# A change to a kernel

A Trainium2 kernel in raw Bass. Each change is traced through the code before it is run; then its result is given, and at the end why.

## The inputs

From the reference program:

~~~python
kernel_name = 'mk_rec_standalone_d1_rec_r8_6376e6'
_drawn_inputs = setup_inputs
def setup_inputs(seed: int=0):
    np.random.seed(seed)
    _w = jnp.asarray
    def _rec_inputs():
        import jax
        import jax.numpy as jnp
        _rk = jax.random.key(seed)
        r_x = -0.00103678 + 1.00048 * jax.random.normal(jax.random.fold_in(_rk, 1), (512, 40, 16), jnp.float32)
        return r_x
    r_x = _rec_inputs()
    def _L0_rec_setup():
        import jax, jax.numpy as jnp
        import numpy as np
        B, M, D = (256, 40, 16)
        LAYERS = [128, 128, 128]
        key = jax.random.key(seed)
        ks = jax.random.split(key, 8)
        s = 0.05
        x = jax.random.normal(ks[0], (B, M, D), jnp.float32)
        w0 = jax.random.normal(ks[1], (128, M * M), jnp.float32) * s
        b0 = jax.random.normal(ks[2], (128,), jnp.float32) * s
        w1 = jax.random.normal(ks[3], (128, 64 * M), jnp.float32) * s
        b1 = jax.random.normal(ks[4], (128,), jnp.float32) * s
        w2 = jax.random.normal(ks[5], (128, 64 * M), jnp.float32) * s
        b2 = jax.random.normal(ks[6], (128,), jnp.float32) * s
        wl = jax.random.normal(ks[7], (1, 64 * 3), jnp.float32) * s
        return {'x': x, 'w0': w0, 'b0': b0, 'w1': w1, 'b1': b1, 'w2': w2, 'b2': b2, 'wl': wl}
    _L0_rec_all = _L0_rec_setup()
    _L0_rec_in = {k: v for k, v in _L0_rec_all.items() if k in ('w0', 'b0', 'w1', 'b1', 'w2', 'b2', 'wl')}
    del _L0_rec_all
    return {'r_x': r_x, 'L0_rec_w0': _L0_rec_in['w0'], 'L0_rec_b0': _L0_rec_in['b0'], 'L0_rec_w1': _L0_rec_in['w1'], 'L0_rec_b1': _L0_rec_in['b1'], 'L0_rec_w2': _L0_rec_in['w2'], 'L0_rec_b2': _L0_rec_in['b2'], 'L0_rec_wl': _L0_rec_in['wl']}
def setup_inputs(seed=0):
    import zlib
    import numpy as np
    out = dict(_drawn_inputs(seed))
    spreads = {}
    factors = {'L0_rec_b2': 8.0}
    for name, (base, spread) in spreads.items():
        noise = np.random.default_rng([zlib.crc32(name.encode()), seed]).standard_normal(out[name].shape)
        drawn = base * np.exp(spread * noise) if base else spread * noise
        out[name] = jnp.asarray(drawn.astype(out[name].dtype))
    for name, factor in factors.items():
        out[name] = (out[name] * factor).astype(out[name].dtype)
    return out
~~~

## The kernel

This version passes the check below.

~~~python
import concourse.bass as bass
from concourse import mybir
from contextlib import ExitStack
B, M, D = 512, 40, 16
N = B * D
O = 128
H = O // 2
CHUNK = 1024
CHUNKS = N // CHUNK
BANK = 512
HALVES = CHUNK // BANK
CB = CHUNK // D
SHIFTS = M // 2 + 1
SPT = 3
T0 = SHIFTS // SPT
P0 = M * SPT
COPIES = 8
XROWS = M + SHIFTS - 1
T1 = M // 2
GT = 4
GROUPS = T1 // GT
ZT = 2
ZSLOTS = 4
I0 = (T0 + ZT - 1) // ZT
I1 = T1 // ZT
GI = GT // ZT
FIRST = I0 + I1
STEP = I0 + 2 * I1
MARK = 4
def cin_kernel(nc, x, x8, w0a, w0b, w1, w2, bias, wl, out):
    fp32 = mybir.dt.float32
    ALU = mybir.AluOpType
    RELU = mybir.ActivationFunctionType.Relu
    AX = mybir.AxisListType.X
    ctx = ExitStack()
    with ctx:
        def sb(name, shape):
            return ctx.enter_context(nc.sbuf_tensor(name, shape, fp32))
        def pb(name, shape):
            return ctx.enter_context(nc.psum_tensor(name, shape, fp32))
        def sem(name):
            return ctx.enter_context(nc.semaphore(name))
        w0a_sb = sb("w0a_sb", [P0, T0, O])
        w0b_sb = sb("w0b_sb", [P0, T0, O])
        w0_sb = sb("w0_sb", [P0, T0, O])
        w1_sb = sb("w1_sb", [128, T1, O])
        w2_sb = sb("w2_sb", [128, T1, H])
        bias_sb = sb("bias_sb", [128, 3])
        wl_sb = sb("wl_sb", [128, 2])
        own = sb("own", [P0, CHUNK])
        shifted = sb("shifted", [P0, T0, CHUNK])
        fields = sb("fields", [128, T1, CHUNK])
        z = sb("z", [128, ZSLOTS, ZT, CHUNK])
        direct01 = sb("direct01", [128, CHUNK])
        direct2 = sb("direct2", [128, BANK])
        feat01 = sb("feat01", [128, B])
        feat2 = sb("feat2", [H, B])
        y_sb = sb("y_sb", [1, B])
        acc0 = pb("acc0", [128, CHUNK])
        acc1 = pb("acc1", [128, CHUNK])
        acc2 = pb("acc2", [128, BANK])
        y_ps = pb("y_ps", [1, B])
        w0_here = sem("w0_here")
        w1_here = sem("w1_here")
        w2_here = sem("w2_here")
        small_here = sem("small_here")
        w0_summed = sem("w0_summed")
        own_here = sem("own_here")
        shifted_here = [sem(f"shifted_here{k}") for k in range(I0)]
        fields_here = [sem(f"fields_here{g}") for g in range(GROUPS)]
        z_made = sem("z_made")
        z_used = sem("z_used")
        acc2_read = sem("acc2_read")
        direct0_out = sem("direct0_out")
        direct1_out = sem("direct1_out")
        prev0_made = sem("prev0_made")
        prev1_made = sem("prev1_made")
        copy_made = sem("copy_made")
        feat01_done = sem("feat01_done")
        feat2_done = sem("feat2_done")
        y_done = sem("y_done")
        y_copied = sem("y_copied")
        y_stored = sem("y_stored")
        def tiles0(k):
            return ZT * k, min(ZT * (k + 1), T0)
        block = ctx.enter_context(nc.Block())
        @block.sync
        def _(sp):
            def load_own(c):
                src = bass.AP(x.tensor, x.offset + c * CHUNK, [[N, M], [0, SPT], [1, CHUNK]])
                sp.dma_start(own[:, :], src).then_inc(own_here, 16)
            def load_shifted(c, k):
                a, b = tiles0(k)
                for t in range(a, b):
                    src = bass.AP(x.tensor, x.offset + SPT * t * N + c * CHUNK, [[N, M], [N, SPT], [1, CHUNK]])
                    sp.dma_start(shifted[:, t, :], src).then_inc(shifted_here[k], 16)
            def load_fields(c, g):
                for j in range(GT * g, GT * (g + 1)):
                    src = bass.AP(x8.tensor, x8.offset + 2 * j * COPIES * N + c * CHUNK,
                                  [[N, 2 * COPIES], [0, H // COPIES], [1, CHUNK]])
                    sp.dma_start(fields[:, j, :], src).then_inc(fields_here[g], 16)
            load_own(0)
            load_shifted(0, 0)
            sp.dma_start(w0a_sb[:], w0a).then_inc(w0_here, 16)
            sp.dma_start(w0b_sb[:], w0b).then_inc(w0_here, 16)
            for k in range(1, I0):
                load_shifted(0, k)
            sp.dma_start(bias_sb[:], bias).then_inc(small_here, 16)
            sp.dma_start(wl_sb[:], wl).then_inc(small_here, 16)
            load_fields(0, 0)
            sp.dma_start(w1_sb[:], w1).then_inc(w1_here, 16)
            for g in range(1, GROUPS):
                load_fields(0, g)
            sp.dma_start(w2_sb[:], w2).then_inc(w2_here, 16)
            sp.wait_ge(z_made, I0)
            load_own(1)
            for k in range(I0):
                load_shifted(1, k)
            def turn(c, shifted_too):
                base = FIRST + STEP * c
                if shifted_too:
                    sp.wait_ge(z_made, base + I0)
                    load_own(c + 2)
                    for k in range(I0):
                        load_shifted(c + 2, k)
                for g in range(GROUPS):
                    sp.wait_ge(z_made, base + I0 + GI * (g + 1))
                    load_fields(c + 1, g)
            with sp.Fori(0, CHUNKS - 2) as c:
                turn(c, True)
            turn(CHUNKS - 2, False)
            sp.wait_ge(y_copied, 1)
            sp.dma_start(out, y_sb[0:1, :]).then_inc(y_stored, 16)
            sp.wait_ge(y_stored, 16)
        @block.vector
        def _(dve):
            def slot_free(n, slot_wait):
                if slot_wait:
                    dve.wait_ge(z_used, n - ZSLOTS + 1)
            def products0(c, n, slot, slot_wait=True):
                for k in range(I0):
                    a, b = tiles0(k)
                    if k == 0:
                        dve.wait_ge(own_here, 16 * (c + 1))
                    dve.wait_ge(shifted_here[k], 16 * (b - a) * (c + 1))
                    slot_free(n + k, slot_wait)
                    nc.vector.tensor_tensor(
                        z[0:P0, (slot + k) % ZSLOTS, 0:b - a, :], shifted[:, a:b, :],
                        own[:, None, :].to_broadcast([P0, b - a, CHUNK]), ALU.mult).then_inc(z_made, 1)
            def products12(n, slot, prev, k):
                slot_free(n + k, True)
                nc.vector.tensor_tensor(
                    z[:, (slot + k) % ZSLOTS, :, :],
                    prev[:, None, :].to_broadcast([128, ZT, CHUNK]),
                    fields[:, ZT * k:ZT * (k + 1), :], ALU.mult).then_inc(z_made, 1)
            def layer1(c, n, slot, sum2):
                dve.wait_ge(prev0_made, c + 1)
                for k in range(I1):
                    if k == MARK and sum2:
                        feature2(c - 1)
                    if k % GI == 0:
                        dve.wait_ge(fields_here[k // GI], 16 * GT * (c + 1))
                    products12(n, slot, acc0, k)
            def layer2(c, n, slot):
                dve.wait_ge(prev1_made, c + 1)
                for k in range(I1):
                    products12(n, slot, acc1, k)
            def feature01(c):
                dve.wait_ge(direct0_out, c + 1)
                dve.wait_ge(direct1_out, c + 1)
                nc.vector.tensor_reduce(feat01[:, bass.ds(c * CB, CB)],
                                        direct01[:, :].rearrange("p (b d) -> p b d", d=D),
                                        AX, ALU.add).then_inc(feat01_done, 1)
            def feature2(c):
                dve.wait_ge(acc2_read, c + 1)
                for i in range(HALVES):
                    nc.vector.tensor_reduce(feat2[:, bass.ds(c * CB + i * (CB // 2), CB // 2)],
                                            direct2[H * i:H * (i + 1), :].rearrange("p (b d) -> p b d", d=D),
                                            AX, ALU.add).then_inc(feat2_done, 1)
            dve.wait_ge(w0_here, 32)
            nc.vector.tensor_tensor(w0_sb[:], w0a_sb[:], w0b_sb[:], ALU.add).then_inc(w0_summed, 1)
            products0(0, 0, 0, slot_wait=False)
            layer1(0, I0, I0 % ZSLOTS, False)
            s = FIRST % ZSLOTS
            with dve.Fori(0, CHUNKS - 1) as c:
                n = FIRST + STEP * c
                products0(c + 1, n, s)
                feature01(c)
                layer2(c, n + I0, s + I0)
                layer1(c + 1, n + I0 + I1, s + I0 + I1, True)
            c = CHUNKS - 1
            feature01(c)
            layer2(c, FIRST + STEP * c, s)
            feature2(c)
            dve.wait_ge(y_done, 1)
            nc.vector.tensor_copy(y_sb[0:1, :], y_ps[0:1, :]).then_inc(y_copied, 1)
        @block.scalar
        def _(act):
            def evacuate(c, used, layer, acc, direct_out, prev_made):
                act.wait_ge(z_used, used)
                nc.scalar.activation(direct01[H * layer:H * (layer + 1), :], acc[H:O, :], RELU,
                                     bias=bias_sb[H:O, layer:layer + 1]).then_inc(direct_out, 1)
                act.wait_ge(direct_out, c + 1)
                nc.scalar.activation(acc[H:O, :], acc[0:H, :], RELU,
                                     bias=bias_sb[0:H, layer:layer + 1]).then_inc(copy_made, 1)
                act.wait_ge(copy_made, 2 * c + layer + 1)
                nc.scalar.activation(acc[0:H, :], acc[0:H, :], RELU,
                                     bias=bias_sb[0:H, layer:layer + 1]).then_inc(prev_made, 1)
            def evacuate2(c, used):
                act.wait_ge(z_used, used)
                nc.scalar.activation(direct2[:, :], acc2[:, :], RELU, bias=bias_sb[:, 2:3]).then_inc(acc2_read, 1)
            act.wait_ge(small_here, 32)
            evacuate(0, I0, 0, acc0, direct0_out, prev0_made)
            evacuate(0, FIRST, 1, acc1, direct1_out, prev1_made)
            with act.Fori(0, CHUNKS - 1) as c:
                n = FIRST + STEP * c
                act.wait_ge(feat01_done, c + 1)
                evacuate(c + 1, n + I0, 0, acc0, direct0_out, prev0_made)
                evacuate2(c, n + I0 + I1)
                evacuate(c + 1, n + STEP, 1, acc1, direct1_out, prev1_made)
            evacuate2(CHUNKS - 1, FIRST + STEP * (CHUNKS - 1) + I1)
        @block.tensor
        def _(pe):
            def layer0(n, slot):
                for k in range(I0):
                    a, b = tiles0(k)
                    pe.wait_ge(z_made, n + k + 1)
                    for t in range(a, b):
                        for h in range(HALVES):
                            last = nc.tensor.matmul(acc0[:, BANK * h:BANK * (h + 1)], w0_sb[:, t, :],
                                                    z[0:P0, (slot + k) % ZSLOTS, t - a, BANK * h:BANK * (h + 1)],
                                                    start=t == 0, stop=t == T0 - 1)
                    last.then_inc(z_used, 1)
            def layer1(n, slot):
                for k in range(I1):
                    pe.wait_ge(z_made, n + k + 1)
                    for t in range(ZT * k, ZT * (k + 1)):
                        for h in range(HALVES):
                            last = nc.tensor.matmul(acc1[:, BANK * h:BANK * (h + 1)], w1_sb[:, t, :],
                                                    z[:, (slot + k) % ZSLOTS, t % ZT, BANK * h:BANK * (h + 1)],
                                                    start=t == 0, stop=t == T1 - 1)
                    last.then_inc(z_used, 1)
            def layer2(n, slot):
                for k in range(I1):
                    pe.wait_ge(z_made, n + k + 1)
                    for t in range(ZT * k, ZT * (k + 1)):
                        for h in range(HALVES):
                            last = nc.tensor.matmul(acc2[H * h:H * (h + 1), :], w2_sb[:, t, :],
                                                    z[:, (slot + k) % ZSLOTS, t % ZT, BANK * h:BANK * (h + 1)],
                                                    start=t == 0, stop=t == T1 - 1)
                    last.then_inc(z_used, 1)
            pe.wait_ge(w0_summed, 1)
            layer0(0, 0)
            pe.wait_ge(w1_here, 16)
            layer1(I0, I0 % ZSLOTS)
            pe.wait_ge(w2_here, 16)
            s = FIRST % ZSLOTS
            with pe.Fori(0, CHUNKS - 1) as c:
                n = FIRST + STEP * c
                layer0(n, s)
                layer2(n + I0, s + I0)
                layer1(n + I0 + I1, s + I0 + I1)
            c = CHUNKS - 1
            layer2(FIRST + STEP * c, s)
            pe.wait_ge(feat01_done, CHUNKS)
            pe.wait_ge(feat2_done, HALVES * CHUNKS)
            nc.tensor.matmul(y_ps[0:1, :], wl_sb[:, 0:1], feat01[:, :], start=True, stop=False)
            nc.tensor.matmul(y_ps[0:1, :], wl_sb[0:H, 1:2], feat2[:, :], start=False, stop=True).then_inc(y_done, 1)
def kernel(r_x, L0_rec_w0, L0_rec_b0, L0_rec_w1, L0_rec_b1, L0_rec_w2, L0_rec_b2, L0_rec_wl):
    import numpy as np
    import concourse.bacc as bacc
    from concourse.bass_utils import run_bass_kernel_spmd
    fp32 = mybir.dt.float32
    xt = np.ascontiguousarray(np.asarray(r_x).transpose(1, 0, 2)).reshape(M, N)
    w0 = np.asarray(L0_rec_w0).reshape(O, M, M)
    m, t, i = np.meshgrid(np.arange(M), np.arange(T0), np.arange(SPT), indexing="ij")
    shift = SPT * t + i
    other = (m + shift) % M
    a = w0[:, m, other].transpose(1, 3, 2, 0)
    b = w0[:, other, m].transpose(1, 3, 2, 0)
    single = ((shift == 0) | (shift == M // 2)).transpose(0, 2, 1)
    b = np.where(single[..., None], np.zeros_like(b), b)
    def rows12(w):
        return np.asarray(w).reshape(O, H, T1, 2).transpose(3, 1, 2, 0).reshape(128, T1, O)
    b0, b1, b2 = (np.asarray(v) for v in (L0_rec_b0, L0_rec_b1, L0_rec_b2))
    wl = np.asarray(L0_rec_wl)[0]
    arrays = {
        "x": np.concatenate([xt, xt], 0)[:XROWS],
        "x8": np.repeat(xt, COPIES, 0),
        "w0a": a.reshape(P0, T0, O),
        "w0b": b.reshape(P0, T0, O),
        "w1": rows12(L0_rec_w1),
        "w2": rows12(L0_rec_w2)[:, :, H:],
        "bias": np.stack([b0, b1, np.concatenate([b2[H:], b2[H:]])], 1),
        "wl": np.stack([wl[:2 * H], np.concatenate([wl[2 * H:], wl[2 * H:]])], 1),
    }
    arrays = {k: np.ascontiguousarray(v) for k, v in arrays.items()}
    nc = bacc.Bacc("TRN2", target_bir_lowering=False, num_devices=1)
    args = [nc.dram_tensor(k, v.shape, fp32, kind="ExternalInput").ap() for k, v in arrays.items()]
    out = nc.dram_tensor("y", (B, 1), fp32, kind="ExternalOutput").ap()
    cin_kernel(nc, *args, out.rearrange("b one -> one b"))
    return run_bass_kernel_spmd(nc, [arrays], core_ids=[0]).results[0]["y"]
~~~

## The check

Each version is built for the chip and then run in the instruction-level simulator with its race detector on. The run must end, and the outputs must be finite and agree with the reference within bounds. A version can fail by a data race, a semaphore race, a deadlock, NaN or inf, wrong values, a read of memory that it has not written, or a refusal by the build. The simulator fills memory that was never written with NaN and refuses most reads of bytes that still belong to an earlier tile.

## Change 1, to the kernel above

~~~diff
--- before.py
+++ after.py
@@ -5,294 +5,432 @@
 N = B * D
 O = 128
 H = O // 2
-CHUNK = 1024
+CHUNK = 512
 CHUNKS = N // CHUNK
-BANK = 512
-HALVES = CHUNK // BANK
+HALF = CHUNK // 2
 CB = CHUNK // D
-SHIFTS = M // 2 + 1
 SPT = 3
-T0 = SHIFTS // SPT
+T0 = (M // 2 + 1) // SPT
 P0 = M * SPT
+STARTS = M + SPT - 1
+T1 = M // 2
+G = 4
+GROUPS = T1 // G
 COPIES = 8
-XROWS = M + SHIFTS - 1
-T1 = M // 2
-GT = 4
-GROUPS = T1 // GT
-ZT = 2
-ZSLOTS = 4
-I0 = (T0 + ZT - 1) // ZT
-I1 = T1 // ZT
-GI = GT // ZT
-FIRST = I0 + I1
-STEP = I0 + 2 * I1
-MARK = 4
-def cin_kernel(nc, x, x8, w0a, w0b, w1, w2, bias, wl, out):
+PAIR = 2
+PAIRS = (T0 + PAIR - 1) // PAIR
+RING = 2
+LOOP_FROM, LOOP_TO = 2, CHUNKS - 2
+def cin_kernel(nc, xs, xf, w0a, w0b, w1, w2, bias, wl, out):
     fp32 = mybir.dt.float32
+    fp32r = mybir.dt.float32r
     ALU = mybir.AluOpType
     RELU = mybir.ActivationFunctionType.Relu
     AX = mybir.AxisListType.X
     ctx = ExitStack()
     with ctx:
-        def sb(name, shape):
-            return ctx.enter_context(nc.sbuf_tensor(name, shape, fp32))
+        def sb(name, shape, dt=fp32):
+            return ctx.enter_context(nc.sbuf_tensor(name, shape, dt))
         def pb(name, shape):
             return ctx.enter_context(nc.psum_tensor(name, shape, fp32))
         def sem(name):
             return ctx.enter_context(nc.semaphore(name))
-        w0a_sb = sb("w0a_sb", [P0, T0, O])
-        w0b_sb = sb("w0b_sb", [P0, T0, O])
         w0_sb = sb("w0_sb", [P0, T0, O])
-        w1_sb = sb("w1_sb", [128, T1, O])
+        w1_hi = sb("w1_hi", [128, T1, O], fp32r)
+        w1_lo = sb("w1_lo", [128, T1, O], fp32r)
         w2_sb = sb("w2_sb", [128, T1, H])
         bias_sb = sb("bias_sb", [128, 3])
-        wl_sb = sb("wl_sb", [128, 2])
+        wl_sb = sb("wl_sb", [128, 3])
         own = sb("own", [P0, CHUNK])
-        shifted = sb("shifted", [P0, T0, CHUNK])
-        fields = sb("fields", [128, T1, CHUNK])
-        z = sb("z", [128, ZSLOTS, ZT, CHUNK])
+        shifted = sb("shifted", [P0, T0 * CHUNK])
+        fields = [sb(f"fields{p}", [128, T1 * CHUNK]) for p in range(2)]
+        z0 = sb("z0", [P0, RING, PAIR * CHUNK])
+        z1 = sb("z1", [128, RING, G * CHUNK])
+        z1_hi = sb("z1_hi", [128, RING, G * CHUNK], fp32r)
+        z1_lo = sb("z1_lo", [128, RING, G * CHUNK], fp32r)
+        z2 = sb("z2", [128, RING, G * CHUNK])
         direct01 = sb("direct01", [128, CHUNK])
-        direct2 = sb("direct2", [128, BANK])
-        feat01 = sb("feat01", [128, B])
+        direct2 = sb("direct2", [128, HALF])
+        feat01 = sb("feat01", [128, B + CB])
         feat2 = sb("feat2", [H, B])
         y_sb = sb("y_sb", [1, B])
+        raw = fields[1][:, 2 * G * CHUNK:]
+        w1_raw = raw[:, 0:T1 * O]
+        w0a_raw = raw[0:P0, T1 * O:(T1 + T0) * O]
+        w0b_raw = raw[0:P0, (T1 + T0) * O:(T1 + 2 * T0) * O]
+        RAW_GROUPS = range(2, GROUPS)
+        own_ps = pb("own_ps", [P0, CHUNK])
         acc0 = pb("acc0", [128, CHUNK])
+        prev0 = pb("prev0", [128, CHUNK])
         acc1 = pb("acc1", [128, CHUNK])
-        acc2 = pb("acc2", [128, BANK])
+        prev1 = pb("prev1", [128, CHUNK])
+        acc2 = pb("acc2", [128, HALF])
         y_ps = pb("y_ps", [1, B])
         w0_here = sem("w0_here")
         w1_here = sem("w1_here")
         w2_here = sem("w2_here")
         small_here = sem("small_here")
         w0_summed = sem("w0_summed")
+        w1_hi_made = sem("w1_hi_made")
+        w1_lo_made = sem("w1_lo_made")
         own_here = sem("own_here")
-        shifted_here = [sem(f"shifted_here{k}") for k in range(I0)]
-        fields_here = [sem(f"fields_here{g}") for g in range(GROUPS)]
-        z_made = sem("z_made")
-        z_used = sem("z_used")
-        acc2_read = sem("acc2_read")
+        own_in_psum = sem("own_in_psum")
+        shifted_here = [sem(f"shifted_here{k}") for k in range(PAIRS)]
+        fields_here = [[sem(f"fields{p}_here{g}") for g in range(GROUPS)] for p in range(2)]
+        z0_made = sem("z0_made")
+        z0_used = sem("z0_used")
+        z1_made = sem("z1_made")
+        z1_hi_made = sem("z1_hi_made")
+        z1_lo_made = sem("z1_lo_made")
+        z1_used = sem("z1_used")
+        z2_made = sem("z2_made")
+        z2_used = sem("z2_used")
         direct0_out = sem("direct0_out")
         direct1_out = sem("direct1_out")
+        direct2_out = sem("direct2_out")
         prev0_made = sem("prev0_made")
         prev1_made = sem("prev1_made")
-        copy_made = sem("copy_made")
+        feat_cleared = sem("feat_cleared")
         feat01_done = sem("feat01_done")
         feat2_done = sem("feat2_done")
         y_done = sem("y_done")
         y_copied = sem("y_copied")
         y_stored = sem("y_stored")
-        def tiles0(k):
-            return ZT * k, min(ZT * (k + 1), T0)
+        def pair(k):
+            return PAIR * k, min(PAIR * (k + 1), T0)
+        def turns(eng, turn, loop_to=LOOP_TO):
+            for c in range(-2, LOOP_FROM):
+                turn(c, c % 2)
+            with eng.Fori(LOOP_FROM, loop_to, 2) as c:
+                turn(c, 0)
+                turn(c + 1, 1)
+            for c in range(loop_to, CHUNKS):
+                turn(c, c % 2)
+        def parts(c):
+            if isinstance(c, int):
+                return c + 2 < CHUNKS, 0 <= c + 1 < CHUNKS, c >= 0
+            return True, True, True
         block = ctx.enter_context(nc.Block())
         @block.sync
         def _(sp):
-            def load_own(c):
-                src = bass.AP(x.tensor, x.offset + c * CHUNK, [[N, M], [0, SPT], [1, CHUNK]])
+            def load_own(q):
+                src = bass.AP(xs.tensor, xs.offset + q * (STARTS * T0 * CHUNK),
+                              [[T0 * CHUNK, M], [0, SPT], [1, CHUNK]])
                 sp.dma_start(own[:, :], src).then_inc(own_here, 16)
-            def load_shifted(c, k):
-                a, b = tiles0(k)
-                for t in range(a, b):
-                    src = bass.AP(x.tensor, x.offset + SPT * t * N + c * CHUNK, [[N, M], [N, SPT], [1, CHUNK]])
-                    sp.dma_start(shifted[:, t, :], src).then_inc(shifted_here[k], 16)
-            def load_fields(c, g):
-                for j in range(GT * g, GT * (g + 1)):
-                    src = bass.AP(x8.tensor, x8.offset + 2 * j * COPIES * N + c * CHUNK,
-                                  [[N, 2 * COPIES], [0, H // COPIES], [1, CHUNK]])
-                    sp.dma_start(fields[:, j, :], src).then_inc(fields_here[g], 16)
+            def load_shifted(q, k):
+                a, b = pair(k)
+                src = bass.AP(xs.tensor, xs.offset + q * (STARTS * T0 * CHUNK) + a * CHUNK,
+                              [[T0 * CHUNK, M], [T0 * CHUNK, SPT], [1, (b - a) * CHUNK]])
+                sp.dma_start(shifted[:, a * CHUNK:b * CHUNK], src).then_inc(shifted_here[k], 16)
+            def load_fields(q, parity, g):
+                src = bass.AP(xf.tensor, xf.offset + (q * GROUPS + g) * (2 * COPIES * G * CHUNK),
+                              [[G * CHUNK, 2 * COPIES], [0, H // COPIES], [1, G * CHUNK]])
+                sp.dma_start(fields[parity][:, g * G * CHUNK:(g + 1) * G * CHUNK],
+                             src).then_inc(fields_here[parity][g], 16)
             load_own(0)
             load_shifted(0, 0)
-            sp.dma_start(w0a_sb[:], w0a).then_inc(w0_here, 16)
-            sp.dma_start(w0b_sb[:], w0b).then_inc(w0_here, 16)
-            for k in range(1, I0):
+            sp.dma_start(w0a_raw, w0a).then_inc(w0_here, 16)
+            sp.dma_start(w0b_raw, w0b).then_inc(w0_here, 16)
+            for k in range(1, PAIRS):
                 load_shifted(0, k)
             sp.dma_start(bias_sb[:], bias).then_inc(small_here, 16)
             sp.dma_start(wl_sb[:], wl).then_inc(small_here, 16)
-            load_fields(0, 0)
-            sp.dma_start(w1_sb[:], w1).then_inc(w1_here, 16)
-            for g in range(1, GROUPS):
-                load_fields(0, g)
-            sp.dma_start(w2_sb[:], w2).then_inc(w2_here, 16)
-            sp.wait_ge(z_made, I0)
-            load_own(1)
-            for k in range(I0):
-                load_shifted(1, k)
-            def turn(c, shifted_too):
-                base = FIRST + STEP * c
-                if shifted_too:
-                    sp.wait_ge(z_made, base + I0)
-                    load_own(c + 2)
-                    for k in range(I0):
-                        load_shifted(c + 2, k)
-                for g in range(GROUPS):
-                    sp.wait_ge(z_made, base + I0 + GI * (g + 1))
-                    load_fields(c + 1, g)
-            with sp.Fori(0, CHUNKS - 2) as c:
-                turn(c, True)
-            turn(CHUNKS - 2, False)
+            load_fields(0, 0, 0)
+            sp.dma_start(w1_raw, w1).then_inc(w1_here, 16)
+            def turn(c, parity):
+                if not isinstance(c, int) or c + 3 < CHUNKS:
+                    sp.wait_ge(own_in_psum, c + 3)
+                    load_own(c + 3)
+                    for k in range(PAIRS):
+                        sp.wait_ge(z0_made, PAIRS * (c + 2) + k + 1)
+                        load_shifted(c + 3, k)
+                if isinstance(c, int) and c == -2:
+                    for g in range(1, GROUPS):
+                        load_fields(0, 0, g)
+                    sp.dma_start(w2_sb[:], w2).then_inc(w2_here, 16)
+                elif isinstance(c, int) and c == -1:
+                    for g in range(GROUPS):
+                        if g == RAW_GROUPS[0]:
+                            sp.wait_ge(w0_summed, 1)
+                            sp.wait_ge(w1_lo_made, 1)
+                        load_fields(1, 1, g)
+                elif not isinstance(c, int) or c + 2 < CHUNKS:
+                    for g in range(GROUPS):
+                        sp.wait_ge(z2_made, GROUPS * c + g + 1)
+                        load_fields(c + 2, parity, g)
+            turns(sp, turn, loop_to=LOOP_TO - 2)
             sp.wait_ge(y_copied, 1)
             sp.dma_start(out, y_sb[0:1, :]).then_inc(y_stored, 16)
             sp.wait_ge(y_stored, 16)
         @block.vector
         def _(dve):
-            def slot_free(n, slot_wait):
-                if slot_wait:
-                    dve.wait_ge(z_used, n - ZSLOTS + 1)
-            def products0(c, n, slot, slot_wait=True):
-                for k in range(I0):
-                    a, b = tiles0(k)
-                    if k == 0:
-                        dve.wait_ge(own_here, 16 * (c + 1))
-                    dve.wait_ge(shifted_here[k], 16 * (b - a) * (c + 1))
-                    slot_free(n + k, slot_wait)
-                    nc.vector.tensor_tensor(
-                        z[0:P0, (slot + k) % ZSLOTS, 0:b - a, :], shifted[:, a:b, :],
-                        own[:, None, :].to_broadcast([P0, b - a, CHUNK]), ALU.mult).then_inc(z_made, 1)
-            def products12(n, slot, prev, k):
-                slot_free(n + k, True)
+            def product0(q, k):
+                a, b = pair(k)
+                if k == 0:
+                    dve.wait_ge(own_in_psum, q + 1)
+                dve.wait_ge(shifted_here[k], 16 * (q + 1))
+                if not isinstance(q, int) or PAIRS * q + k >= RING:
+                    dve.wait_ge(z0_used, PAIRS * q + k - RING + 1)
                 nc.vector.tensor_tensor(
-                    z[:, (slot + k) % ZSLOTS, :, :],
-                    prev[:, None, :].to_broadcast([128, ZT, CHUNK]),
-                    fields[:, ZT * k:ZT * (k + 1), :], ALU.mult).then_inc(z_made, 1)
-            def layer1(c, n, slot, sum2):
-                dve.wait_ge(prev0_made, c + 1)
-                for k in range(I1):
-                    if k == MARK and sum2:
-                        feature2(c - 1)
-                    if k % GI == 0:
-                        dve.wait_ge(fields_here[k // GI], 16 * GT * (c + 1))
-                    products12(n, slot, acc0, k)
-            def layer2(c, n, slot):
-                dve.wait_ge(prev1_made, c + 1)
-                for k in range(I1):
-                    products12(n, slot, acc1, k)
-            def feature01(c):
-                dve.wait_ge(direct0_out, c + 1)
-                dve.wait_ge(direct1_out, c + 1)
-                nc.vector.tensor_reduce(feat01[:, bass.ds(c * CB, CB)],
-                                        direct01[:, :].rearrange("p (b d) -> p b d", d=D),
+                    z0[:, k % RING, 0:(b - a) * CHUNK].rearrange("p (t n) -> p t n", n=CHUNK),
+                    own_ps[:, None, :].to_broadcast([P0, b - a, CHUNK]),
+                    shifted[:, a * CHUNK:b * CHUNK].rearrange("p (t n) -> p t n", n=CHUNK),
+                    ALU.mult).then_inc(z0_made, 1)
+            def product(z, slot, prev, parity, g):
+                return nc.vector.tensor_tensor(
+                    z[:, slot, :].rearrange("p (t n) -> p t n", n=CHUNK),
+                    prev[:, None, :].to_broadcast([128, G, CHUNK]),
+                    fields[parity][:, g * G * CHUNK:(g + 1) * G * CHUNK].rearrange("p (t n) -> p t n", n=CHUNK),
+                    ALU.mult)
+            def product1(q, parity, g):
+                if g == 0:
+                    dve.wait_ge(prev0_made, q + 1)
+                dve.wait_ge(fields_here[parity][g], 8 * (q - parity) + 16)
+                if not isinstance(q, int) or GROUPS * q + g >= RING:
+                    dve.wait_ge(z1_lo_made, GROUPS * q + g - RING + 2)
+                product(z1, (GROUPS * parity + g) % RING, prev0, parity, g).then_inc(z1_made, 1)
+            def product2(q, parity, g):
+                if g == 0:
+                    dve.wait_ge(prev1_made, q + 1)
+                if not isinstance(q, int) or GROUPS * q + g >= RING:
+                    dve.wait_ge(z2_used, GROUPS * q + g - RING + 1)
+                product(z2, (GROUPS * parity + g) % RING, prev1, parity, g).then_inc(z2_made, 1)
+            def sum01(c, rows=slice(0, 128)):
+                if rows.start == 0:
+                    dve.wait_ge(direct0_out, c + 2)
+                if rows.stop == 128:
+                    dve.wait_ge(direct1_out, c + 1)
+                nc.vector.tensor_reduce(feat01[rows, bass.ds((c + 1) * CB, CB)],
+                                        direct01[rows, :].rearrange("p (b d) -> p b d", d=D),
                                         AX, ALU.add).then_inc(feat01_done, 1)
-            def feature2(c):
-                dve.wait_ge(acc2_read, c + 1)
-                for i in range(HALVES):
-                    nc.vector.tensor_reduce(feat2[:, bass.ds(c * CB + i * (CB // 2), CB // 2)],
+            def sum2(q):
+                dve.wait_ge(direct2_out, q + 1)
+                for i in range(2):
+                    nc.vector.tensor_reduce(feat2[:, bass.ds(q * CB + i * (CB // 2), CB // 2)],
                                             direct2[H * i:H * (i + 1), :].rearrange("p (b d) -> p b d", d=D),
                                             AX, ALU.add).then_inc(feat2_done, 1)
+            def turn(c, parity):
+                layer0, layer1, layer2 = parts(c)
+                def p0(k):
+                    if layer0:
+                        product0(c + 2, k)
+                def p1(g):
+                    if layer1:
+                        product1(c + 1, 1 - parity, g)
+                def p2(g):
+                    if layer2:
+                        product2(c, parity, g)
+                p1(0)
+                p0(0)
+                p0(1)
+                p1(1)
+                p0(2)
+                p0(3)
+                p2(0)
+                p1(2)
+                if not isinstance(c, int) or 0 <= c < CHUNKS - 1:
+                    sum01(c)
+                elif c == -1:
+                    sum01(c, slice(0, H))
+                elif c == CHUNKS - 1:
+                    sum01(c, slice(H, 128))
+                p2(1)
+                p1(3)
+                if not isinstance(c, int) or c >= 1:
+                    sum2(c - 1)
+                p2(2)
+                p1(4)
+                p2(3)
+                p2(4)
             dve.wait_ge(w0_here, 32)
-            nc.vector.tensor_tensor(w0_sb[:], w0a_sb[:], w0b_sb[:], ALU.add).then_inc(w0_summed, 1)
-            products0(0, 0, 0, slot_wait=False)
-            layer1(0, I0, I0 % ZSLOTS, False)
-            s = FIRST % ZSLOTS
-            with dve.Fori(0, CHUNKS - 1) as c:
-                n = FIRST + STEP * c
-                products0(c + 1, n, s)
-                feature01(c)
-                layer2(c, n + I0, s + I0)
-                layer1(c + 1, n + I0 + I1, s + I0 + I1, True)
-            c = CHUNKS - 1
-            feature01(c)
-            layer2(c, FIRST + STEP * c, s)
-            feature2(c)
+            nc.vector.tensor_tensor(w0_sb[:], w0a_raw.rearrange("p (t o) -> p t o", o=O),
+                                    w0b_raw.rearrange("p (t o) -> p t o", o=O), ALU.add).then_inc(w0_summed, 1)
+            nc.vector.memset(feat01[H:128, 0:CB], 0.0).then_inc(feat_cleared, 1)
+            nc.vector.memset(feat01[0:H, B:B + CB], 0.0).then_inc(feat_cleared, 1)
+            turns(dve, turn)
+            sum2(CHUNKS - 1)
             dve.wait_ge(y_done, 1)
             nc.vector.tensor_copy(y_sb[0:1, :], y_ps[0:1, :]).then_inc(y_copied, 1)
+        @block.gpsimd
+        def _(pool):
+            pool.wait_ge(w1_hi_made, 1)
+            nc.gpsimd.tensor_tensor(w1_lo[:].rearrange("p t o -> p (t o)"), w1_raw,
+                                    w1_hi[:].rearrange("p t o -> p (t o)").bitcast(fp32),
+                                    ALU.subtract).then_inc(w1_lo_made, 1)
+            def turn(c, parity):
+                if not parts(c)[1]:
+                    return
+                for g in range(GROUPS):
+                    n = GROUPS * (c + 1) + g
+                    slot = (GROUPS * (1 - parity) + g) % RING
+                    pool.wait_ge(z1_hi_made, n + 1)
+                    if not isinstance(c, int) or n >= RING:
+                        pool.wait_ge(z1_used, n - RING + 1)
+                    nc.gpsimd.tensor_tensor(z1_lo[:, slot, :], z1[:, slot, :], z1_hi[:, slot, :].bitcast(fp32),
+                                            ALU.subtract).then_inc(z1_lo_made, 1)
+            turns(pool, turn)
         @block.scalar
         def _(act):
-            def evacuate(c, used, layer, acc, direct_out, prev_made):
-                act.wait_ge(z_used, used)
+            def split(q, parity, g):
+                n = GROUPS * q + g
+                slot = (GROUPS * parity + g) % RING
+                act.wait_ge(z1_made, n + 1)
+                if not isinstance(q, int) or n >= RING:
+                    act.wait_ge(z1_used, n - RING + 1)
+                nc.scalar.copy(z1_hi[:, slot, :], z1[:, slot, :]).then_inc(z1_hi_made, 1)
+            def own_to_psum(q):
+                act.wait_ge(own_here, 16 * (q + 1))
+                if not isinstance(q, int) or q >= 1:
+                    act.wait_ge(z0_made, PAIRS * q)
+                nc.scalar.copy(own_ps[:, :], own[:, :]).then_inc(own_in_psum, 1)
+            def evacuate(layer, acc, prev, direct_out, prev_made):
                 nc.scalar.activation(direct01[H * layer:H * (layer + 1), :], acc[H:O, :], RELU,
                                      bias=bias_sb[H:O, layer:layer + 1]).then_inc(direct_out, 1)
-                act.wait_ge(direct_out, c + 1)
-                nc.scalar.activation(acc[H:O, :], acc[0:H, :], RELU,
-                                     bias=bias_sb[0:H, layer:layer + 1]).then_inc(copy_made, 1)
-                act.wait_ge(copy_made, 2 * c + layer + 1)
-                nc.scalar.activation(acc[0:H, :], acc[0:H, :], RELU,
+                nc.scalar.activation(prev[0:H, :], acc[0:H, :], RELU, bias=bias_sb[0:H, layer:layer + 1])
+                nc.scalar.activation(prev[H:O, :], acc[0:H, :], RELU,
                                      bias=bias_sb[0:H, layer:layer + 1]).then_inc(prev_made, 1)
-            def evacuate2(c, used):
-                act.wait_ge(z_used, used)
-                nc.scalar.activation(direct2[:, :], acc2[:, :], RELU, bias=bias_sb[:, 2:3]).then_inc(acc2_read, 1)
-            act.wait_ge(small_here, 32)
-            evacuate(0, I0, 0, acc0, direct0_out, prev0_made)
-            evacuate(0, FIRST, 1, acc1, direct1_out, prev1_made)
-            with act.Fori(0, CHUNKS - 1) as c:
-                n = FIRST + STEP * c
-                act.wait_ge(feat01_done, c + 1)
-                evacuate(c + 1, n + I0, 0, acc0, direct0_out, prev0_made)
-                evacuate2(c, n + I0 + I1)
-                evacuate(c + 1, n + STEP, 1, acc1, direct1_out, prev1_made)
-            evacuate2(CHUNKS - 1, FIRST + STEP * (CHUNKS - 1) + I1)
+            def evacuate0(q):
+                act.wait_ge(z0_used, PAIRS * (q + 1))
+                if not isinstance(q, int) or q >= 1:
+                    act.wait_ge(feat01_done, q)
+                    act.wait_ge(z1_made, GROUPS * q)
+                evacuate(0, acc0, prev0, direct0_out, prev0_made)
+            def evacuate1(q):
+                act.wait_ge(z1_used, GROUPS * (q + 1))
+                if not isinstance(q, int) or q >= 1:
+                    act.wait_ge(z2_made, GROUPS * q)
+                    act.wait_ge(feat01_done, q + 1)
+                evacuate(1, acc1, prev1, direct1_out, prev1_made)
+            def evacuate2(q):
+                act.wait_ge(z2_used, GROUPS * (q + 1))
+                if not isinstance(q, int) or q >= 1:
+                    act.wait_ge(feat2_done, 2 * q)
+                nc.scalar.activation(direct2[:, :], acc2[:, :], RELU, bias=bias_sb[:, 2:3]).then_inc(direct2_out, 1)
+            def turn(c, parity):
+                layer0, layer1, layer2 = parts(c)
+                if layer0:
+                    own_to_psum(c + 2)
+                if isinstance(c, int) and c == -2:
+                    act.wait_ge(w1_here, 16)
+                    nc.scalar.copy(w1_hi[:].rearrange("p t o -> p (t o)"), w1_raw).then_inc(w1_hi_made, 1)
+                    act.wait_ge(small_here, 32)
+                if layer1:
+                    split(c + 1, 1 - parity, 0)
+                if layer2:
+                    evacuate1(c)
+                if not isinstance(c, int) or c >= 1:
+                    evacuate2(c - 1)
+                if layer1:
+                    for g in range(1, GROUPS):
+                        split(c + 1, 1 - parity, g)
+                if layer0:
+                    evacuate0(c + 2)
+            turns(act, turn)
+            evacuate2(CHUNKS - 1)
         @block.tensor
         def _(pe):
-            def layer0(n, slot):
-                for k in range(I0):
-                    a, b = tiles0(k)
-                    pe.wait_ge(z_made, n + k + 1)
-                    for t in range(a, b):
-                        for h in range(HALVES):
-                            last = nc.tensor.matmul(acc0[:, BANK * h:BANK * (h + 1)], w0_sb[:, t, :],
-                                                    z[0:P0, (slot + k) % ZSLOTS, t - a, BANK * h:BANK * (h + 1)],
-                                                    start=t == 0, stop=t == T0 - 1)
-                    last.then_inc(z_used, 1)
-            def layer1(n, slot):
-                for k in range(I1):
-                    pe.wait_ge(z_made, n + k + 1)
-                    for t in range(ZT * k, ZT * (k + 1)):
-                        for h in range(HALVES):
-                            last = nc.tensor.matmul(acc1[:, BANK * h:BANK * (h + 1)], w1_sb[:, t, :],
-                                                    z[:, (slot + k) % ZSLOTS, t % ZT, BANK * h:BANK * (h + 1)],
-                                                    start=t == 0, stop=t == T1 - 1)
-                    last.then_inc(z_used, 1)
-            def layer2(n, slot):
-                for k in range(I1):
-                    pe.wait_ge(z_made, n + k + 1)
-                    for t in range(ZT * k, ZT * (k + 1)):
-                        for h in range(HALVES):
-                            last = nc.tensor.matmul(acc2[H * h:H * (h + 1), :], w2_sb[:, t, :],
-                                                    z[:, (slot + k) % ZSLOTS, t % ZT, BANK * h:BANK * (h + 1)],
-                                                    start=t == 0, stop=t == T1 - 1)
-                    last.then_inc(z_used, 1)
+            def sums0(q, k):
+                a, b = pair(k)
+                if k == 0 and (not isinstance(q, int) or q >= 1):
+                    pe.wait_ge(prev0_made, q)
+                pe.wait_ge(z0_made, PAIRS * q + k + 1)
+                for t in range(a, b):
+                    last = nc.tensor.matmul(acc0[:, :], w0_sb[:, t, :],
+                                            z0[:, k % RING, (t - a) * CHUNK:(t - a + 1) * CHUNK],
+                                            start=t == 0, stop=t == T0 - 1)
+                last.then_inc(z0_used, 1)
+            def sums1(q, parity, g):
+                slot = (GROUPS * parity + g) % RING
+                if g == 0 and (not isinstance(q, int) or q >= 1):
+                    pe.wait_ge(prev1_made, q)
+                pe.wait_ge(z1_lo_made, GROUPS * q + g + 2)
+                for t in range(G):
+                    at = slice(t * CHUNK, (t + 1) * CHUNK)
+                    j = G * g + t
+                    nc.tensor.matmul(acc1[:, :], w1_hi[:, j, :], z1_hi[:, slot, at], start=j == 0, stop=False)
+                    nc.tensor.matmul(acc1[:, :], w1_hi[:, j, :], z1_lo[:, slot, at], start=False, stop=False)
+                    last = nc.tensor.matmul(acc1[:, :], w1_lo[:, j, :], z1_hi[:, slot, at],
+                                            start=False, stop=j == T1 - 1)
+                last.then_inc(z1_used, 1)
+            def sums2(q, parity, g):
+                slot = (GROUPS * parity + g) % RING
+                if g == 0 and (not isinstance(q, int) or q >= 1):
+                    pe.wait_ge(direct2_out, q)
+                pe.wait_ge(z2_made, GROUPS * q + g + 1)
+                for t in range(G):
+                    j = G * g + t
+                    for h in range(2):
+                        at = t * CHUNK + h * HALF
+                        last = nc.tensor.matmul(acc2[H * h:H * (h + 1), :], w2_sb[:, j, :],
+                                                z2[:, slot, at:at + HALF], start=j == 0, stop=j == T1 - 1)
+                last.then_inc(z2_used, 1)
+            def turn(c, parity):
+                layer0, layer1, layer2 = parts(c)
+                if isinstance(c, int) and c == 0:
+                    pe.wait_ge(w2_here, 16)
+                def s0(k):
+                    if layer0:
+                        sums0(c + 2, k)
+                def s1(g):
+                    if layer1:
+                        sums1(c + 1, 1 - parity, g)
+                def s2(g):
+                    if layer2:
+                        sums2(c, parity, g)
+                s0(0)
+                s0(1)
+                s1(0)
+                s0(2)
+                s0(3)
+                s1(1)
+                s2(0)
+                s2(1)
+                s1(2)
+                s2(2)
+                s1(3)
+                s2(3)
+                s1(4)
+                s2(4)
             pe.wait_ge(w0_summed, 1)
-            layer0(0, 0)
-            pe.wait_ge(w1_here, 16)
-            layer1(I0, I0 % ZSLOTS)
-            pe.wait_ge(w2_here, 16)
-            s = FIRST % ZSLOTS
-            with pe.Fori(0, CHUNKS - 1) as c:
-                n = FIRST + STEP * c
-                layer0(n, s)
-                layer2(n + I0, s + I0)
-                layer1(n + I0 + I1, s + I0 + I1)
-            c = CHUNKS - 1
-            layer2(FIRST + STEP * c, s)
-            pe.wait_ge(feat01_done, CHUNKS)
-            pe.wait_ge(feat2_done, HALVES * CHUNKS)
-            nc.tensor.matmul(y_ps[0:1, :], wl_sb[:, 0:1], feat01[:, :], start=True, stop=False)
-            nc.tensor.matmul(y_ps[0:1, :], wl_sb[0:H, 1:2], feat2[:, :], start=False, stop=True).then_inc(y_done, 1)
+            turns(pe, turn)
+            pe.wait_ge(small_here, 32)
+            pe.wait_ge(feat_cleared, 2)
+            pe.wait_ge(feat01_done, CHUNKS + 1)
+            pe.wait_ge(feat2_done, 2 * CHUNKS)
+            nc.tensor.matmul(y_ps[0:1, :], wl_sb[:, 0:1], feat01[:, 0:B], start=True, stop=False)
+            nc.tensor.matmul(y_ps[0:1, :], wl_sb[:, 1:2], feat01[:, CB:B + CB], start=False, stop=False)
+            nc.tensor.matmul(y_ps[0:1, :], wl_sb[0:H, 2:3], feat2[:, :], start=False, stop=True).then_inc(y_done, 1)
 def kernel(r_x, L0_rec_w0, L0_rec_b0, L0_rec_w1, L0_rec_b1, L0_rec_w2, L0_rec_b2, L0_rec_wl):
     import numpy as np
     import concourse.bacc as bacc
     from concourse.bass_utils import run_bass_kernel_spmd
     fp32 = mybir.dt.float32
-    xt = np.ascontiguousarray(np.asarray(r_x).transpose(1, 0, 2)).reshape(M, N)
+    xt = np.asarray(r_x).transpose(1, 0, 2).reshape(M, CHUNKS, CHUNK)
+    start, tile = np.arange(STARTS)[:, None], np.arange(T0)[None, :]
+    xs = xt[(start + SPT * tile) % M].transpose(2, 0, 1, 3)
+    xf = xt.reshape(GROUPS, G, 2, CHUNKS, CHUNK).transpose(3, 0, 2, 1, 4)
+    xf = np.repeat(xf[:, :, :, None], COPIES, 3)
     w0 = np.asarray(L0_rec_w0).reshape(O, M, M)
-    m, t, i = np.meshgrid(np.arange(M), np.arange(T0), np.arange(SPT), indexing="ij")
+    m, i, t = np.meshgrid(np.arange(M), np.arange(SPT), np.arange(T0), indexing="ij")
     shift = SPT * t + i
     other = (m + shift) % M
-    a = w0[:, m, other].transpose(1, 3, 2, 0)
-    b = w0[:, other, m].transpose(1, 3, 2, 0)
-    single = ((shift == 0) | (shift == M // 2)).transpose(0, 2, 1)
-    b = np.where(single[..., None], np.zeros_like(b), b)
+    a = w0[:, m, other].transpose(1, 2, 3, 0)
+    b = w0[:, other, m].transpose(1, 2, 3, 0)
+    b = np.where(((shift == 0) | (shift == M // 2))[..., None], np.zeros_like(b), b)
     def rows12(w):
         return np.asarray(w).reshape(O, H, T1, 2).transpose(3, 1, 2, 0).reshape(128, T1, O)
     b0, b1, b2 = (np.asarray(v) for v in (L0_rec_b0, L0_rec_b1, L0_rec_b2))
-    wl = np.asarray(L0_rec_wl)[0]
+    l0, l1, l2 = np.asarray(L0_rec_wl)[0].reshape(3, H)
+    none = np.zeros_like(l0)
     arrays = {
-        "x": np.concatenate([xt, xt], 0)[:XROWS],
-        "x8": np.repeat(xt, COPIES, 0),
-        "w0a": a.reshape(P0, T0, O),
-        "w0b": b.reshape(P0, T0, O),
-        "w1": rows12(L0_rec_w1),
+        "xs": xs,
+        "xf": xf,
+        "w0a": a.reshape(P0, T0 * O),
+        "w0b": b.reshape(P0, T0 * O),
+        "w1": rows12(L0_rec_w1).reshape(128, T1 * O),
         "w2": rows12(L0_rec_w2)[:, :, H:],
         "bias": np.stack([b0, b1, np.concatenate([b2[H:], b2[H:]])], 1),
-        "wl": np.stack([wl[:2 * H], np.concatenate([wl[2 * H:], wl[2 * H:]])], 1),
+        "wl": np.stack([np.concatenate(v) for v in ([l0, none], [none, l1], [l2, none])], 1),
     }
     arrays = {k: np.ascontiguousarray(v) for k, v in arrays.items()}
     nc = bacc.Bacc("TRN2", target_bir_lowering=False, num_devices=1)
~~~

### Trace

**Step 1. The diff in order.**
- Constants: CHUNK 512, so CHUNKS = 8192/512 = 16, HALF 256, CB 32, T0 7, P0 120, STARTS 42, G 4, GROUPS 5, PAIRS 4, RING 2, loop 2 to 14.
- SBUF: w1 and z1 are split into fp32r hi and lo parts; `fields` becomes two tensors; raw weights are staged in the tail of `fields[1]`; z becomes z0, z1, z2, two slots each; feat01 has 544 columns.
- PSUM: own_ps, acc0, prev0, acc1, prev1, acc2 (256 columns), y_ps.
- Semaphores: one set of z0, z1, z2 counters, plus `w1_lo_made`, `z1_lo_made` and `feat_cleared`.
- - Sync: loads gated on own_in_psum, z0_made and z2_made.
- Vector: product0, product1, product2, shifted sums.
- GPSIMD: new, makes `w1_lo` and `z1_lo`.
- Scalar: hi copies, own copy to PSUM, three evacuations.
- Tensor: interleaved sums0, sums1 (three fp32r matmuls per tile), sums2.
- Host: arrays rearranged, wl has three columns.

**Step 2. Space.** Bytes per partition: w0 3584, w1_hi and w1_lo 20480, w2 5120, bias and wl 24, own 2048, shifted 14336, fields 81920, z0 8192, z1 family and z2 65536, direct 3072, feat01 2176, feat2 2048, y 2048. The total is 210584. The Trainium skill's SBUF page gives 224 − 16, about 208 KiB usable. It fits with about 2,200 spare, small padding included. PSUM needs five full banks, then 1 KiB for acc2 and 2 KiB for y_ps. If y_ps were placed directly behind acc2 it would straddle two banks; whether the allocator aligns to banks is not printed, so this stays an open risk.

**Step 3. Are the raw weights overwritten too early?** `raw` starts at element 4096 of fields[1] and needs 2560 + 896 + 896 = 4352 of 6144. Elements 4096 and up are groups 2 to 4. Before group 2 of chunk 1, Sync runs `sp.wait_ge(w0_summed, 1)` and `sp.wait_ge(w1_lo_made, 1)`. The Scalar read of w1_raw precedes `w1_hi_made`, which Pool waits for. Those two waits close it.

**Step 4. Layer 0.** product0(0,0) waits own_in_psum 1 and shifted_here 16. For k=2 it waits z0_used ≥ 1, which is sums0(0,0). Slot k%2 agrees with the global number because PAIRS is even. own_ps is rewritten after `z0_made, PAIRS * q`, so Scalar and Vector do not meet in that bank. The load of shifted(c+3,k) waits 4(c+2)+k+1, exactly product0(c+2,k). acc0 restarts after prev0_made ≥ q. The operands are one PSUM and one SBUF input, which is legal on Vector.

**Step 5. Feature sums.** sum01(c) waits direct0_out c+2 and direct1_out c+1, and stores at column 32(c+1): layer 0 of chunk c+1 and layer 1 of chunk c. The final matmuls use columns 0:512 with l0 and 32:544 with l1. The two unused corners are cleared by the memsets. There are 17 sums and PE waits CHUNKS+1 = 17. evacuate0(q) waits feat01_done q and evacuate1(q) waits q+1, which cover the last readers. Counts agree.

**Step 6. Is prev[0:H] ordered, having no increment of its own?** Its successor on Scalar carries prev_made. The skill calls the Scalar queue strict FIFO; it does not state in those words that a later completion covers an earlier write. This is left as a smaller doubt.

**Step 7. The layer 1 counters, first trips.** With n = 5q + g, the increments are:
- Vector: `product(z1, ...).then_inc(z1_made, 1)`, one per n.
- Scalar split: waits z1_made n+1, and z1_used n−1 for n ≥ 2.
- Pool: `ALU.subtract).then_inc(z1_lo_made, 1)`, one per n, so group n brings z1_lo_made to n+1.
- The weight subtraction increments a different semaphore, `w1_lo_made`.

The waits are `pe.wait_ge(z1_lo_made, GROUPS * q + g + 2)`, i.e. n+2, and on Vector `GROUPS * q + g - RING + 2`, i.e. n. Both are one more than the increments printed here require: PE needs n+1, Vector needs n−1. Does the extra one come from somewhere? The only increment of `z1_lo_made` is inside the Pool `turn`. So PE's sums1(n) waits for the lo part of group n+1.

**Step 8. Does it stop at once?** n=0: PE waits 2, which needs group 1. product1(0,1) has n=1 and no ring wait, its split and lo need no z1_used, so PE proceeds. n=1: PE waits 3; group 2 needs z1_lo_made 2 on Vector and z1_used 1 on Scalar and Pool, both met. In general, lo of n+1 needs z1_used ≥ n, which sums1(n−1) has given. It runs, lagging one group.

**Step 9. Across a chunk boundary, middle trip c=4.** sums1(5,4), n=29, waits 31, so group 30, product1(6,0), in Vector's turn 5. Vector must finish turn 4: p2(4) waits z2_used 23, which is sums2(4,2), and that lies before s1(4) on PE. prev0_made 7 needs evacuate0(6): z0_used 28 and z1_made 30 are reached, and feat01_done 6 comes from sum01(4). Scalar's turn 5 starts with own_to_psum(7), needing z0_made 28, reached. split(30) waits z1_used 29, n=28 done. No cycle here.

**Step 10. The last trip.** parts(c) gives layer1 for c+1 < 16, so the last is c=14, q=15. Pool makes n = 0 to 79, and z1_lo_made ends at 80. PE at sums1(15,4), n=79, waits 5·15 + 4 + 2 = 81. In turn 15 layer1 is false on Vector, Scalar and Pool, so there is no group 80. Nothing can raise the semaphore to 81. PE stops before sums2(14,4). Scalar's evacuate1(15) waits z1_used 80 and has 79; Vector waits at sum01(15) for direct1_out or earlier; Sync waits y_copied 1 for ever.

**Step 11. Remaining places.** Does PE read w1_lo unordered? Its subtraction precedes every z1_lo on the Pool queue, core by core, and the extra group gives distance; this is less certain than step 10 since the w1_lo semaphore is not waited on by PE. z2: product2(n) waits z2_used n−1 and sums2 waits z2_made n+1, exact. The fields reload waits z2_made per group; since layer 2 reads a chunk after layer 1, that covers both readers.

**Step 12. Weighing.** The wait for 81 against 80 increments is met on every schedule. The bank placement of y_ps and the FIFO doubts are only possible and rest on unseen behaviour. The forecast is a run that never ends, with PE on z1_lo_made in the last layer 1 group.

Verdict before the run: it deadlocks (chance of passing: 3 in 100).

### Result

The version deadlocked.

~~~text
DeadlockException: Deadlock detected!
simulate(): machine quiescent with 40 timeline(s) still parked — deadlock:
  core 0 I-1130: parked on SemWait { wait: SyncWait { sync_type: semaphore, id: 128, ant_name: Some("z1_used"), wait_mode: sem_ge_imm, wait_value: Some(80), wait_reg: None }, receive_overhead_ns: 4 }
  core 0 I-1889: parked on SemWait { wait: SyncWait { sync_type: semaphore, id: 127, ant_name: Some("z1_lo_made"), wait_mode: sem_ge_imm, wait_value: Some(81), wait_reg: None }, receive_overhead_ns: 29 }
~~~

## Trying a fix

Steps 7 and 10 found this fault: I-1889 is parked on `z1_lo_made` at 81 against 80 increments, and I-1130 on `z1_used` at 80 follows. Both offsets count the weight subtraction, which increments `w1_lo_made`; a repair corrects both and makes PE wait for `w1_lo_made`.

~~~diff
--- before.py
+++ after.py
@@ -188,5 +188,5 @@
                 dve.wait_ge(fields_here[parity][g], 8 * (q - parity) + 16)
                 if not isinstance(q, int) or GROUPS * q + g >= RING:
-                    dve.wait_ge(z1_lo_made, GROUPS * q + g - RING + 2)
+                    dve.wait_ge(z1_lo_made, GROUPS * q + g - RING + 1)
                 product(z1, (GROUPS * parity + g) % RING, prev0, parity, g).then_inc(z1_made, 1)
             def product2(q, parity, g):
@@ -344,5 +344,7 @@
                 if g == 0 and (not isinstance(q, int) or q >= 1):
                     pe.wait_ge(prev1_made, q)
-                pe.wait_ge(z1_lo_made, GROUPS * q + g + 2)
+                if g == 0 and isinstance(q, int) and q == 0:
+                    pe.wait_ge(w1_lo_made, 1)
+                pe.wait_ge(z1_lo_made, GROUPS * q + g + 1)
                 for t in range(G):
                     at = slice(t * CHUNK, (t + 1) * CHUNK)
~~~

PE's last layer 1 wait becomes 80, which Pool reaches. Vector's wait becomes n-1, exactly the lo part of the group that last used the slot. The new wait on `w1_lo_made` needs only the weight load, the Scalar copy and Pool, none of which needs PE. Both counted waits only loosen, so no cycle appears. The tail, the final matmuls and the fp32r values were never reached before and remain the risk, a modest one. Chance of passing: 87 in 100.

The patched version passed the check.

The run confirms that the waits now end and the outputs agree; the patched version was not run on a chip. The offsets cure the fault and give up none of the change. The hunks were not tested alone, so the run does not show that the added wait for `w1_lo_made` is needed. "never reached before" is false of the fp32r matmuls: all layer 1 groups but the last had run; only their values had not been compared.

## Why change 1 failed

A `wait_ge` above the sum of all increments that its semaphore can receive never passes; the rule comes from the code, whose increments can be totalled. Before the change PE waited for `n + k + 1` on `z_made`, exactly the product it was about to read, so its last wait equalled the last increment. A chip would hang too: the Trainium skill's page on debugging hangs describes an unsatisfiable semaphore wait as a cause (not run).

The trace in hindsight. The trace's forecast was right. Step 7 found both waits one too high and step 10 decided it. Step 10's "or earlier" is the true case: Vector parks at `p2(0)` of turn 15, on `prev1_made` 16, ahead of `sum01`. The surplus on Vector alone would not hang: there n = 79 needs only 79, which is reached. Step 2's bank placement rests on an unseen allocator and step 6 on a doubt about Scalar. Step 11's doubt over `w1_lo` is answered in the patched version by PE's own wait. Its pass settles the other two doubts for the simulator only.

To carry over. Where a change gives a semaphore its own counter, total its increments over the whole run and compare that with the last trip's wait: a surplus of one can run as mere lag until no later group exists.
